# A change to a kernel

A Trainium2 kernel in Tile for eight cores. Each change is traced through the code before it is run; then its result is given, and at the end why.

## The inputs

From the reference program:

~~~python
kernel_name = 'mk_conv_preact_d2_conv_nchw384_ef7619'
~~~

The reference program's inputs, by name, type and shape, before any split over the cores:

~~~text
x: bfloat16 [8, 384, 32, 32]
L0_conv_ln_w: bfloat16 [384]
L0_conv_ln_b: bfloat16 [384]
L0_conv_in_proj_w: bfloat16 [1536, 384]
L0_conv_conv_w: bfloat16 [768, 3]
L0_conv_conv_b: bfloat16 [768]
L0_conv_x_proj_w: bfloat16 [56, 768]
L0_conv_dt_proj_w: bfloat16 [768, 24]
L0_conv_dt_proj_b: bfloat16 [768]
L0_conv_A_log: bfloat16 [768, 16]
L0_conv_D: bfloat16 [768]
L0_conv_out_proj_w: bfloat16 [384, 768]
L0_conv_mlp_w1: bfloat16 [1536, 384]
L0_conv_mlp_b1: bfloat16 [1536]
L0_conv_mlp_w2: bfloat16 [384, 1536]
L0_conv_mlp_b2: bfloat16 [384]
L1_conv_gate_w: bfloat16 [384, 4]
L1_conv_gate_b: bfloat16 [4]
L1_conv_w1: bfloat16 [4, 384, 384]
L1_conv_b1: bfloat16 [4, 384]
L1_conv_w2: bfloat16 [4, 384, 384]
L1_conv_b2: bfloat16 [4, 384]
~~~

## The kernel

This version passes the check below.

~~~python
from contextlib import ExitStack
import ml_dtypes
import numpy as np
import concourse.bass as bass
from concourse import mybir
F32 = mybir.dt.float32
BF = mybir.dt.bfloat16
AF = mybir.ActivationFunctionType
ALU = mybir.AluOpType
AX = mybir.AxisListType
ET = mybir.EngineType
P = 128
CT = 3
DB = 6
NS = 16
HT = 12
L = 1024
TC = 512
NB = TC // P
def input_shard_spec():
    return {"x": (("core_a", "core_b", "hbm"), None, None, None)}
def kernel(tc, ins, outs):
    nc = tc.nc
    out = outs[0]
    with ExitStack() as es:
        es.enter_context(nc.allow_low_precision(reason="bf16 operands"))
        es.enter_context(nc.allow_non_contiguous_dma(reason="small parameter loads"))
        K = Kern(tc, ins, out, es)
        with tc.manual_schedule(engines={ET.PE, ET.Activation, ET.DVE, ET.Pool, ET.SP}):
            K.run()
class Kern:
    ZR = NB * NS * P
    def __init__(self, tc, ins, out, es):
        self.tc, self.nc, self.ins, self.out, self.es = tc, tc.nc, ins, out, es
        self.cp = es.enter_context(tc.tile_pool(name="cp", bufs=1))
        self.ps = es.enter_context(tc.tile_pool(name="ps", bufs=1, space=bass.MemoryType.PSUM))
        self.scanning, self.phase = False, None
        self.dram = es.enter_context(tc.tile_pool(name="dr", bufs=1, space=bass.MemoryType.DRAM))
    def c(self, shape, dt, name, tag=None, bufs=1):
        return self.cp.tile(shape, dt, name=name, tag=tag or name, bufs=bufs)
    def open_banks(self, scanning):
        if self.phase is not None:
            self.phase.close()
        self.phase = self.es.enter_context(ExitStack())
        self.scanning = scanning
        self.pb = self.phase.enter_context(
            self.tc.tile_pool(name="pb%d" % int(scanning) + ("a" if self.turn is None else "b"), bufs=1,
                              space=bass.MemoryType.PSUM)
        )
        self.turn = -1
    turn = None
    def g(self, dt=F32, tag="g"):
        n = 512 if dt == F32 else 1024
        if tag == "g":
            return self.ps.tile([P, n], dt, name="psg", tag="g", bufs=3)
        if tag == "y":
            return self.pb.tile([P, n], dt, name="psy", tag="y", bufs=1)
        if self.scanning:
            return self.pb.tile([P, 2 * n], dt, name="psb", tag="b", bufs=2)
        return self.pb.tile([P, n], dt, name="psb", tag="b", bufs=4)
    def nb(self):
        self.turn = (self.turn + 1) % 7
        return self.g(tag="gb"[self.turn % 2] if self.turn < 6 else "b")
    def act(self, out, in_, func, bias=0.0, scale=1.0):
        return self.nc.scalar.activation(out, in_, func, bias=bias, scale=scale)
    def warm(self, n):
        ps = self.nb()
        for _ in range(n):
            self.nc.tensor.matmul(
                ps[:].rearrange("p (a b) -> p a b", a=4), lhsT=self.ones[:],
                rhs=self.ones[:].unsqueeze(1).to_broadcast([P, 4, P]), start=True, stop=True,
            )
    def run(self):
        self.open_banks(False)
        self.load()
        self.params()
        sc, sh = self.groupnorm1()
        self.layernorm0(sc, sh)
        self.first_chunk(sc, sh)
        self.open_banks(True)
        self.scan_all()
        self.open_banks(False)
        self.tail()
    def load(self):
        nc, ins = self.nc, self.ins
        self.xt = self.c([P, CT, L], BF, "xt")
        xv = ins["x"][0].rearrange("(k p) h w -> p k (h w)", p=P)
        for k in range(CT):
            (nc.sync, nc.scalar, nc.sync)[k].dma_start(out=self.xt[:, k, :], in_=xv[:, k, :])
        nc.scalar.preload_act_table_set("natural_log_exp_and_others")
        grp = (np.arange(384)[:, None] // 12 == np.arange(384)[None, :] // 12)
        gt = nc.inline_tensor(np.ascontiguousarray(grp.astype(ml_dtypes.bfloat16)), name="grpmat")
        self.gmat = self.c([P, CT, 384], BF, "gmat")
        nc.scalar.dma_start(out=self.gmat[:], in_=gt[:, :].rearrange("(k p) c -> p k c", p=P))
        self.w_in = self.c([P, CT, HT * P], BF, "w_in", tag="w_in")
        wi = ins["L0_conv_in_proj_w"]
        nc.sync.dma_start_transpose(self.w_in[:, :, 0:DB * P], wi[0:DB * P, :])
        self.rows = self.c([64, P], BF, "rows")
        r = 0
        self.vec_at = {}
        for name, n in (
            ("L0_conv_ln_w", 3), ("L0_conv_ln_b", 3), ("L0_conv_conv_b", 6), ("L0_conv_dt_proj_b", 6),
            ("L0_conv_D", 6), ("L0_conv_mlp_b1", 12), ("L0_conv_mlp_b2", 3), ("L1_conv_b1", 12),
        ):
            src = ins[name]
            if len(src.shape) == 2:
                src = src.rearrange("e (k p) -> (e k) p", p=P)
            else:
                src = src.rearrange("(k p) -> k p", p=P)
            nc.sync.dma_start(out=self.rows[r:r + n, :], in_=src)
            self.vec_at[name] = r
            r += n
        self.nrows = r
        self.cw = self.c([P, DB, 3], BF, "cw")
        nc.gpsimd.dma_start(out=self.cw[:], in_=ins["L0_conv_conv_w"].rearrange("(j p) k -> p j k", p=P))
        self.nat_x = self.c([56, DB * P], BF, "nat_x", tag="hid", bufs=2)
        nc.gpsimd.dma_start(out=self.nat_x[:], in_=ins["L0_conv_x_proj_w"][:, :])
        self.nat_dt = self.c([P, DB, 24], BF, "nat_dt")
        nc.gpsimd.dma_start(out=self.nat_dt[:], in_=ins["L0_conv_dt_proj_w"].rearrange("(j p) r -> p j r", p=P))
        self.alog = self.c([P, DB, NS], BF, "alog")
        nc.gpsimd.dma_start(out=self.alog[:], in_=ins["L0_conv_A_log"].rearrange("(j p) n -> p j n", p=P))
        nc.sync.dma_start_transpose(self.w_in[:, :, DB * P:], wi[DB * P:, :])
    def late_loads(self):
        nc, ins = self.nc, self.ins
        self.gw = self.c([P, CT, 4], BF, "gw")
        self.gb = self.c([1, 4], BF, "gb")
        self.b2 = self.c([4, 384], BF, "b2")
        self.w_out = self.c([P, DB, 384], BF, "w_out")
        self.w_m1 = self.c([P, CT, HT * P], BF, "w_m1")
        self.w_m2 = self.c([P, HT, 384], BF, "w_m2")
        self.w_e2 = self.c([P, CT, HT * P], BF, "w_e2")
        def small():
            nc.sync.dma_start(out=self.gw[:], in_=ins["L1_conv_gate_w"].rearrange("(k p) e -> p k e", p=P))
            nc.sync.dma_start(out=self.gb[:], in_=ins["L1_conv_gate_b"].rearrange("(a e) -> a e", a=1))
            nc.sync.dma_start(out=self.b2[:], in_=ins["L1_conv_b2"][:, :])
        big = [
            (self.w_out, ins["L0_conv_out_proj_w"][:, :]), (self.w_m1, ins["L0_conv_mlp_w1"][:, :]),
            (self.w_m2, ins["L0_conv_mlp_w2"][:, :]), (self.w_e2, ins["L1_conv_w2"].rearrange("e o d -> (e o) d")),
        ]
        return [small] + [lambda w=w, src=src: nc.sync.dma_start_transpose(w[:], src) for w, src in big]
    def zero_diag(self):
        nc = self.nc
        self.zd = self.dram.tile([P * (self.ZR + 1)], BF, name="zd")
        z = self.c([P, 2048], BF, "zeros", tag="hid", bufs=2)
        nc.gpsimd.memset(z[:], 0.0)
        full = self.zd[0:P * self.ZR].rearrange("(t b r) -> t b r", t=P, b=NB)
        nc.sync.dma_start(out=full, in_=z[:].unsqueeze(1).to_broadcast([P, NB, 2048]))
    def put_diag(self, half=0):
        diag = self.zd[:].rearrange("(t r) -> t r", r=self.ZR + 1)[:, 0:self.ZR]
        diag = diag.rearrange("t (m q) -> t m q", q=P)[:, half * 32:, 0]
        self.nc.sync.dma_start(out=diag, in_=self.bt[:, half:, :, :].rearrange("p h t n -> p (h t n)"))
    def get_diag(self, ch, half, parts=1):
        dg = self.c([P, NB, 8, P], BF, "dg", tag="dg", bufs=3)
        src = self.zd[0:P * self.ZR].rearrange("(t h b n q) -> t h b n q", t=P, h=2, b=NB, n=8)
        self.diag[ch, half] = dg
        m = NB // parts
        return [
            lambda i=i: self.nc.sync.dma_start(
                out=dg[:, i * m:(i + 1) * m, :, :], in_=src[:, half, i * m:(i + 1) * m, :, :]
            )
            for i in range(parts)
        ]
    def get_c(self, ch, half, parts=1):
        cb = self.c([P, 8, TC], BF, "cb", tag="cb", bufs=3)
        self.Cb[ch, half] = cb
        m = 8 // parts
        return [
            lambda i=i: self.nc.sync.dma_start(
                out=cb[:, i * m:(i + 1) * m, :],
                in_=self.cd[ch][half * 8 + i * m:half * 8 + (i + 1) * m, :].partition_broadcast(P),
            )
            for i in range(parts)
        ]
    def load_e1(self):
        self.w_e1 = self.c([P, CT, HT * P], BF, "w_e1", tag="w_in")
        self.nc.sync.dma_start_transpose(self.w_e1[:], self.ins["L1_conv_w1"].rearrange("e d c -> (e d) c"))
    def params(self):
        nc = self.nc
        self.ones = self.c([P, P], BF, "ones")
        nc.gpsimd.memset(self.ones[:], 1.0)
        self.ident = self.c([P, P], BF, "ident")
        nc.gpsimd.affine_select(
            self.ident[:], self.ones[:], pattern=[[1, P]], compare_op=ALU.is_equal, fill=0.0,
            base=0, channel_multiplier=-1,
        )
        self.inv_c = self.c([P, P], BF, "inv_c")
        nc.gpsimd.memset(self.inv_c[:], 1.0 / P)
        self.eps = self.c([P, 1], F32, "eps")
        nc.gpsimd.memset(self.eps[:], 1e-5)
        self.w_x = self.c([P, DB, 64], BF, "w_x")
        nc.gpsimd.memset(self.w_x[:], 0.0)
        self.xtail = self.c([P, DB, 2], BF, "xtail")
        nc.gpsimd.memset(self.xtail[:], 0.0)
        self.st2 = self.c([P, CT, 2, 6], F32, "st2")
        self.state = self.c([P, DB, NS], BF, "state")
        self.dA = [self.c([P, 2, TC], F32, "dA%d" % i) for i in range(5)]
        self.h2 = [self.c([P, 2, TC], BF, "h2_%d" % i) for i in range(4)]
        self.hc = [self.c([P, 2, TC], BF, "hc_%d" % i) for i in range(5)]
        for t in self.dA:
            nc.gpsimd.memset(t[:, :, 0:1], 0.0)
        self.zero_diag()
        self.warm(8)
        self.st1 = self.c([P, CT, 2, 6], F32, "st1")
        for k in range(CT):
            for h in range(2):
                nc.vector.bn_stats(self.st1[:, k, h, :], self.xt[:, k, h * 512:(h + 1) * 512])
    def params2(self):
        nc = self.nc
        pv = self.g(BF)
        nc.tensor.transpose(pv[:, 0:self.nrows], self.rows[0:self.nrows, :], self.ident[0:self.nrows, 0:self.nrows])
        self.vec = self.c([P, 64], F32, "vec")
        nc.vector.tensor_copy(self.vec[:, 0:self.nrows], pv[:, 0:self.nrows])
        def col(name):
            r = self.vec_at[name]
            return lambda k: self.vec[:, r + k:r + k + 1]
        self.v = {n: col(n) for n in self.vec_at}
    def params3(self):
        nc = self.nc
        px = self.g(BF)
        for j in range(DB):
            nc.tensor.transpose(px[:, j * 56:(j + 1) * 56], self.nat_x[:, j * P:(j + 1) * P], self.ident[0:56, 0:56])
        pxv = px[:, 0:DB * 56].rearrange("p (j r) -> p j r", j=DB)
        nc.vector.tensor_copy(self.w_x[:, :, 0:24], pxv[:, :, 0:24])
        nc.vector.tensor_copy(self.w_x[:, :, 32:64], pxv[:, :, 24:56])
        self.w_dt = self.c([24, DB * P], BF, "w_dt")
        pd = self.g(BF)
        for j in range(DB):
            nc.tensor.transpose(pd[0:24, j * P:(j + 1) * P], self.nat_dt[:, j, :], self.ident[:])
        nc.vector.tensor_copy(self.w_dt[:], pd[0:24, 0:DB * P])
        self.A = self.c([P, DB, NS], F32, "A")
        self.act(self.A[:], self.alog[:], AF.Exp)
        nc.gpsimd.tensor_scalar(self.A[:], self.A[:], -1.0, None, op0=ALU.mult)
        self.dconv = self.c([P, DB, 3, P], BF, "dconv")
        cwf = self.c([P, DB, 3], F32, "cwf")
        nc.gpsimd.tensor_copy(cwf[:], self.cw[:])
        nc.gpsimd.affine_select(
            self.dconv[:].rearrange("p j k q -> p (j k) q"),
            cwf[:].rearrange("p j k -> p (j k)").unsqueeze(2).to_broadcast([P, DB * 3, P]),
            pattern=[[0, DB * 3], [1, P]], compare_op=ALU.is_equal, fill=0.0, base=0, channel_multiplier=-1,
        )
        self.dskip = self.c([P, DB, P], BF, "dskip")
        rD = self.vec_at["L0_conv_D"]
        nc.gpsimd.affine_select(
            self.dskip[:], self.vec[:, rD:rD + DB].unsqueeze(2).to_broadcast([P, DB, P]),
            pattern=[[0, DB], [1, P]], compare_op=ALU.is_equal, fill=0.0, base=0, channel_multiplier=-1,
        )
    def gn_affine(self, stats, nm):
        nc = self.nc
        mv = self.c([P, CT, 2], F32, nm + "mv")
        for k in range(CT):
            nc.vector.bn_aggr(mv[:, k, :], stats[:, k, :, :])
        sq = self.c([P, CT, 1], F32, nm + "sq")
        nc.vector.tensor_tensor(sq[:], mv[:, :, 0:1], mv[:, :, 0:1], op=ALU.mult)
        nc.vector.tensor_tensor(mv[:, :, 1:2], mv[:, :, 1:2], sq[:], op=ALU.add)
        mh = self.c([P, CT, 2, 2], BF, nm + "mh")
        nc.vector.tensor_copy(mh[:, :, 0, :], mv[:])
        nc.vector.tensor_tensor(mh[:, :, 1, :], mv[:], mh[:, :, 0, :], op=ALU.subtract)
        pg = self.g(tag="y")
        for ko in range(CT):
            ks = [(k, i) for k in range(CT) if abs(k - ko) <= 1 for i in range(2)]
            for i, (k, part) in enumerate(ks):
                nc.tensor.matmul(
                    pg[:, ko * 2:ko * 2 + 2], lhsT=self.gmat[:, k, ko * P:(ko + 1) * P], rhs=mh[:, k, part, :],
                    start=(i == 0), stop=(i == len(ks) - 1),
                )
        gm = self.c([P, CT, 2], F32, nm + "gm")
        nc.vector.tensor_scalar(
            gm[:], pg[:, 0:CT * 2].rearrange("p (k s) -> p k s", s=2), 1.0 / 12.0, None, op0=ALU.mult
        )
        nc.vector.tensor_tensor(sq[:], gm[:, :, 0:1], gm[:, :, 0:1], op=ALU.mult)
        var = self.c([P, CT], F32, nm + "var")
        nc.vector.tensor_tensor(var[:].unsqueeze(2), gm[:, :, 1:2], sq[:], op=ALU.subtract)
        nc.vector.tensor_scalar(var[:], var[:], 0.0, 1e-5, op0=ALU.max, op1=ALU.add)
        sc = self.c([P, CT], F32, nm + "sc")
        self.act(sc[:], var[:], AF.Ln)
        self.act(sc[:], sc[:], AF.Exp, scale=-0.5)
        sh = self.c([P, CT], F32, nm + "sh")
        nc.vector.scalar_tensor_tensor(
            sh[:].unsqueeze(2), gm[:, :, 0:1], -1.0, sc[:].unsqueeze(2), op0=ALU.mult, op1=ALU.mult
        )
        return sc, sh
    def groupnorm1(self):
        r = self.gn_affine(self.st1, "g1")
        self.xn = self.c([P, CT, L], BF, "xn")
        return r
    def ln_norm(self, h, sc, sh):
        s = slice(h * 512, (h + 1) * 512)
        for k in range(CT):
            self.nc.vector.tensor_scalar(
                self.xn[:, k, s], self.xt[:, k, s], sc[:, k:k + 1], sh[:, k:k + 1], op0=ALU.mult, op1=ALU.add
            )
        pm = self.g(tag="y")
        for k in range(CT):
            self.nc.tensor.matmul(pm[:], lhsT=self.inv_c[:], rhs=self.xn[:, k, s], start=(k == 0), stop=(k == 2))
        return pm
    def ln_center(self, h, k, pm, sq, pool):
        s = slice(h * 512, (h + 1) * 512)
        d = self.c([P, 512], BF, "lnd", tag="yg", bufs=6)
        self.nc.vector.scalar_tensor_tensor(
            d[:], pm[:], -1.0 / 3.0, self.xn[:, k, s], op0=ALU.mult, op1=ALU.add
        )
        if pool is None:
            pass
        elif pool:
            self.nc.gpsimd.tensor_tensor(sq[:, k, :], d[:], d[:], op=ALU.mult)
        else:
            self.act(sq[:, k, :], d[:], AF.Square)
        return d
    def ln_var(self, sq, tag="y"):
        pe = self.g(tag=tag)
        for k in range(CT):
            self.nc.tensor.matmul(pe[:], lhsT=self.inv_c[:], rhs=sq[:, k, :], start=(k == 0), stop=(k == 2))
        return pe
    def ln_rstd(self, pe):
        v = self.c([P, 512], F32, "lnv", tag="hid", bufs=2)
        self.act(v[:], pe[:], AF.Ln, bias=self.eps[:], scale=1.0 / 3.0)
        rs = self.c([P, 512], BF, "lnr", tag="yg", bufs=6)
        self.act(rs[:], v[:], AF.Exp, scale=-0.5)
        return rs
    def ln_out(self, h, ds, rs, act=False):
        s = slice(h * 512, (h + 1) * 512)
        nc = self.nc
        for k in range(CT):
            nc.vector.tensor_tensor(ds[k][:], ds[k][:], rs[:], op=ALU.mult)
            w, b = self.v["L0_conv_ln_w"](k), self.v["L0_conv_ln_b"](k)
            if act:
                self.act(self.xn[:, k, s], ds[k][:], AF.Identity, bias=b, scale=w)
            else:
                nc.vector.tensor_scalar(self.xn[:, k, s], ds[k][:], w, b, op0=ALU.mult, op1=ALU.add)
    def layernorm0(self, sc, sh):
        sq = self.c([P, CT, 512], BF, "xsq", tag="scr", bufs=1)
        self.warm(8)
        pm = self.ln_norm(0, sc, sh)
        self.warm(6)
        ds = [self.ln_center(0, k, pm, sq, False) for k in range(CT)]
        pe = self.ln_var(sq)
        self.params2()
        self.warm(7)
        rs = self.ln_rstd(pe)
        self.ln_out(0, ds, rs)
        self.params3()
    def first_chunk(self, sc, sh):
        nc = self.nc
        self.xc, self.dt, self.uT, self.diag, self.Cb, self.zs, self.cd, self.box, self.yg = ({} for _ in range(9))
        xms = []
        pss = [self.nb() for j in range(3)]
        for k in range(CT):
            for j in range(3):
                nc.tensor.matmul(
                    pss[j][:], lhsT=self.w_in[:, k, j * P:(j + 1) * P], rhs=self.xn[:, k, 0:TC],
                    start=(k == 0), stop=(k == CT - 1),
                )
        for j in range(DB):
            if j < 3:
                ps = pss[j]
            else:
                ps = self.nb()
                self.mm3(ps, self.w_in, j * P, 0)
            xm = self.c([P, TC + 2], BF, "xm0", tag=("xm", "u")[j % 2], bufs=3)
            nc.gpsimd.tensor_copy(xm[:, 0:2], self.xtail[:, j, :])
            if j % 2:
                nc.vector.tensor_copy(xm[:, 2:TC + 2], ps[:])
            else:
                self.act(xm[:, 2:TC + 2], ps[:], AF.Copy)
            nc.gpsimd.tensor_copy(self.xtail[:, j, :], xm[:, TC:TC + 2])
            xms.append(xm)
        for j in range(DB):
            ps = self.nb()
            for k in range(3):
                nc.tensor.matmul(ps[:], lhsT=self.dconv[:, j, k, :], rhs=xms[j][:, k:k + TC], start=(k == 0), stop=(k == 2))
            xc = self.c([P, TC], BF, "xc", tag="xc", bufs=8)
            self.act(xc[:], ps[:], AF.Silu, bias=self.v["L0_conv_conv_b"](j))
            self.xc[0, j] = xc
        sq1 = self.c([P, CT, 512], BF, "xsq", tag="scr", bufs=1)
        self.dbc_unit(0, nc.vector.tensor_copy)
        pm1 = self.ln_norm(1, sc, sh)
        self.bt_unit(0, nc.vector.tensor_copy, put=1)
        self.dt_mm(0, range(3))
        cbs = self.get_c(0, 0, 2) + self.get_c(0, 1)
        cbs[0]()
        dg = self.c([P, NB, 8, P], BF, "dg", tag="dg", bufs=3)
        self.diag[0, 0] = dg
        for i0 in (0, 4):
            for tb in range(NB):
                nc.gpsimd.affine_select(
                    dg[:, tb, i0:i0 + 4, :], self.bt[:, 0, tb, i0:i0 + 4].unsqueeze(2).to_broadcast([P, 4, P]),
                    pattern=[[0, 4], [1, P]], compare_op=ALU.is_equal, fill=0.0, base=0, channel_multiplier=-1,
                )
        self.u_unit(0, 0, nc.vector, pe=True)
        nc.scalar.preload_act_table_set("natural_log_exp_and_others")
        cbs[1]()
        self.get_diag(0, 1)[0]()
        cbs[2]()
        self.u_unit(0, 1, nc.vector)
        self.u_unit(0, 2, nc.vector)
        ds1 = [self.ln_center(1, k, pm1, sq1, None) for k in range(CT)]
        box = {}
        def squares():
            for k in range(CT):
                self.act(sq1[:, k, :], ds1[k][:], AF.Square)
        def var():
            box["pe"] = self.ln_var(sq1, "g")
        def rstd():
            box["rs"] = self.ln_rstd(box["pe"])
        self.ln1 = [squares, var, rstd, lambda: self.ln_out(1, ds1, box["rs"], act=True)]
    def dt_mm(self, ch, js):
        for j in js:
            self.dt_part(ch, j)
        self.dt_evac(ch, js)
    def dt_part(self, ch, j):
        ps = self.g()
        self.nc.tensor.matmul(ps[:], lhsT=self.w_dt[:, j * P:(j + 1) * P], rhs=self.dbc[0:24, :], start=True, stop=True)
        self.box["dt", j] = ps
    def dt_evac(self, ch, js):
        for j in js:
            dt = self.c([P, TC], BF, "dt", tag="dt", bufs=5)
            self.act(dt[:], self.box["dt", j][:], AF.Softplus, bias=self.v["L0_conv_dt_proj_b"](j))
            self.dt[ch, j] = dt
    def u_unit(self, ch, j, eng, pe=False):
        nc = self.nc
        u = self.c([P, TC + 2], BF, "u", tag="u", bufs=3)
        eng.tensor_tensor(u[:, 0:TC], self.dt[ch, j][:], self.xc[ch, j][:], op=ALU.mult)
        uT = self.c([P, NB, P], BF, "uT", tag="uT", bufs=5)
        if pe:
            pt = self.g(BF)
            for tb in range(NB):
                nc.tensor.transpose(pt[:, tb * P:(tb + 1) * P], u[:, tb * P:(tb + 1) * P], self.ident[:])
            nc.vector.tensor_copy(uT[:], pt[:, 0:NB * P].rearrange("p (t d) -> p t d", t=NB))
        else:
            nc.sync.dma_start_transpose(uT[:], u[:, 0:TC])
        self.uT[ch, j] = uT
    def dbc_unit(self, ch, evac):
        self.dbc_part(ch, range(DB))
        self.dbc_evac(ch, evac)
    def dbc_part(self, ch, js):
        if js[0] == 0:
            self.box["dbc"] = self.nb() if ch == 0 else self.g()
        for j in js:
            self.nc.tensor.matmul(
                self.box["dbc"][0:64, :], lhsT=self.w_x[:, j, :], rhs=self.xc[ch, j][:], start=(j == 0), stop=(j == DB - 1)
            )
    def dbc_evac(self, ch, evac):
        dbc = self.c([64, TC], BF, "dbc", tag="dbc", bufs=1)
        evac(dbc[:], self.box["dbc"][0:64, :])
        self.dbc = dbc
        cd = self.dram.tile([NS, TC], BF, name="cd%d" % ch)
        self.nc.sync.dma_start(out=cd[:, :], in_=dbc[48:64, :])
        self.cd[ch] = cd
    def bt_unit(self, ch, evac, put=0):
        self.bt_part()
        self.bt_evac(evac, put)
    def bt_part(self):
        pb = self.box["bt"] = self.g(BF)
        for tb in range(NB):
            self.nc.tensor.transpose(
                pb[:, tb * NS:(tb + 1) * NS], self.dbc[32:48, tb * P:(tb + 1) * P], self.ident[32:48, 32:48]
            )
    def bt_evac(self, evac, put=0):
        bt = self.c([P, 2, NB, 8], BF, "bt", tag="bt", bufs=1)
        evac(
            bt[:].rearrange("p h t n -> p t h n"),
            self.box["bt"][:, 0:NB * NS].rearrange("p (t h n) -> p t h n", t=NB, h=2),
        )
        self.bt = bt
        self.put_diag(put)
    def mm3(self, ps, w, col0, ch):
        for k in range(CT):
            self.nc.tensor.matmul(
                ps[:], lhsT=w[:, k, col0:col0 + P], rhs=self.xn[:, k, ch * TC:(ch + 1) * TC],
                start=(k == 0), stop=(k == CT - 1),
            )
    def z_part(self, ch, j):
        ps = self.box["z", j] = self.g()
        self.mm3(ps, self.w_in, (DB + j) * P, ch)
    def z_evac(self, ch, js):
        for j in js:
            zs = self.c([P, TC], BF, "zs", tag="zs", bufs=6)
            self.act(zs[:], self.box["z", j][:], AF.Silu)
            self.zs[ch, j] = zs
    def xm_part(self, ch, j):
        ps = self.box["xm", j] = self.g()
        self.mm3(ps, self.w_in, j * P, ch)
    def xm_evac(self, ch, js):
        for j in js:
            xm = self.c([P, TC + 2], BF, "xm", tag="xm", bufs=3)
            self.act(xm[:, 0:2], self.xtail[:, j, :], AF.Copy)
            self.act(xm[:, 2:TC + 2], self.box["xm", j][:], AF.Copy)
            self.box["xms", j] = xm
    def conv_part(self, ch, j):
        ps = self.box["cv", j] = self.g()
        xm = self.box["xms", j]
        for k in range(3):
            self.nc.tensor.matmul(ps[:], lhsT=self.dconv[:, j, k, :], rhs=xm[:, k:k + TC], start=(k == 0), stop=(k == 2))
    def conv_evac(self, ch, js):
        for j in js:
            xc = self.c([P, TC], BF, "xc", tag="xc", bufs=8)
            self.act(xc[:], self.box["cv", j][:], AF.Silu, bias=self.v["L0_conv_conv_b"](j))
            self.xc[ch, j] = xc
    def plan(self):
        at, early = {}, {}
        nc = self.nc
        act_work = ("z_evac", "dt_evac", "xm_evac", "conv_evac", "dbc_evac", "bt_evac", "o_evac", "m1_evac")
        def put(s, f, *a):
            if f.__name__ in act_work or s in (1, 7, 10) or (f == self.inject and a[1] == 1):
                early.setdefault(s // 2, []).append(lambda: f(*a))
            else:
                at.setdefault(s, []).append(lambda: f(*a))
        def group(s, part, evac, ch, js, lag=2, **kw):
            for i, j in enumerate(js):
                put(s + i, part, ch, j)
            put(s + len(js) - 1 + lag, evac, ch, js)
        A, B = (0, 1, 2), (3, 4, 5)
        copy = lambda o, i: self.act(o, i, AF.Copy)
        for s, u in zip((1, 4, 7, 10), self.ln1):
            put(s, u)
        group(13, self.z_part, self.z_evac, 0, A)
        for j in B:
            put(20, self.dt_part, 0, j)
        put(23, self.dt_evac, 0, B)
        for i, j in enumerate(B):
            put(26 + 3 * i, self.u_unit, 0, j, nc.gpsimd)
        for s, u in zip((12, 30, 40, 50, 66), self.late_loads()):
            put(s, u)
        group(31, self.z_part, self.z_evac, 0, B)
        group(38, self.xm_part, self.xm_evac, 1, A)
        group(44, self.conv_part, self.conv_evac, 1, A)
        group(50, self.xm_part, self.xm_evac, 1, B)
        group(56, self.conv_part, self.conv_evac, 1, B)
        put(62, self.dbc_part, 1, range(3)); put(63, self.dbc_part, 1, range(3, 6))
        put(65, self.dbc_evac, 1, copy)
        put(67, self.bt_part)
        for j in A:
            put(67, self.dt_part, 1, j)
        put(68, self.bt_evac, copy)
        put(70, self.dt_evac, 1, A)
        for i, j in enumerate(A):
            put(72 + 3 * i, self.u_unit, 1, j, nc.gpsimd)
        def fetch(half, kind, i):
            if i == 0:
                self.box["f", kind] = (self.get_diag if kind == 0 else self.get_c)(1, half, 2)
            self.box["f", kind][i]()
        for s, half in ((73, 0), (90, 1)):
            for i in range(4):
                put(s + 2 * i, fetch, half, i % 2, i // 2)
        group(84, self.z_part, self.z_evac, 1, A)
        for k in range(CT):
            put(105 + 2 * k, self.o_part, 0, k, range(3))
            put(106 + 2 * k, self.o_part, 0, k, range(3, 6))
            put(108 + 2 * k, self.o_evac, 0, k)
        for j in B:
            put(113, self.dt_part, 1, j)
        put(115, self.dt_evac, 1, B)
        for i, j in enumerate(B):
            put(117 + 3 * i, self.u_unit, 1, j, nc.gpsimd)
        group(121, self.z_part, self.z_evac, 1, B)
        put(127, self.load_e1)
        for i in range(4):
            group(129 + 8 * i, self.m1_part, self.m1_evac, 0, range(3 * i, 3 * i + 3))
        for k in range(CT):
            for i in range(3):
                put(160 + 5 * k + i, self.m2_part, 0, k, range(4 * i, 4 * i + 4))
            put(164 + 5 * k, self.m2_fin, 0, k)
        for db in range(DB):
            put(96 + 16 * db - 12, self.inject, db, 0)
            put(96 + 16 * db - 10, self.inject, db, 1)
            put(96 + 16 * db - 9, self.inject, db, 2)
        for k in range(CT):
            put(176 + k, self.o_part, 1, k, range(4))
            put(185 + k, self.o_part, 1, k, range(4, 5))
        return at, early
    def inject(self, db, part):
        nc = self.nc
        if part == 0:
            d0 = self.box["d0"] = self.c([P, 1], F32, "d0", bufs=2)
            nc.gpsimd.tensor_copy(d0[:], self.dt[1, db][:, 0:1])
        elif part == 1:
            e0 = self.box["e0"] = self.c([P, NS], F32, "e0", bufs=2)
            self.act(e0[:], self.A[:, db, :], AF.Exp, scale=self.box["d0"][:, 0:1])
        else:
            v = self.c([P, NS], BF, "vinj", bufs=2)
            nc.gpsimd.tensor_tensor(v[:], self.box["e0"][:], self.state[:, db, :], op=ALU.mult)
            self.vinj[db] = v
    def scan_all(self):
        nc = self.nc
        pairs = [(ch, db, n) for ch in range(2) for db in range(DB) for n in range(0, NS, 2)]
        LEAD, LAG = 4, 4
        yps, self.vinj = {}, {}
        pend = []
        at, early = self.plan()
        def emit_exp(p):
            ch, db, n = pairs[p]
            for i in range(2):
                self.act(
                    self.dA[p % 5][:, i, 1:], self.dt[ch, db][:, 1:], AF.Exp, scale=self.A[:, db, n + i:n + i + 1]
                )
        def side(s):
            for u in at.get(s, ()):
                u()
        def input_pair(p):
            ch, db, n = pairs[p]
            pb = pbs[p] = self.g(tag="b")
            for i in range(2):
                for tb in reversed(range(NB)):
                    o = i * TC + tb * P
                    nc.tensor.matmul(
                        pb[:, o:o + P], lhsT=self.uT[ch, db][:, tb, :],
                        rhs=self.diag[ch, n // 8][:, tb, (n + i) % 8, :], start=True, stop=(ch == 0 or tb > 0),
                    )
                if ch:
                    nc.tensor.matmul(
                        pb[:, i * TC:i * TC + 1], lhsT=self.ident[:], rhs=self.vinj[db][:, n + i:n + i + 1],
                        start=False, stop=True,
                    )
        for p in range(LEAD):
            emit_exp(p)
        pbs = {}
        input_pair(0)
        for p, (ch, db, n) in enumerate(pairs):
            for u in early.get(p, ()):
                u()
            if p + LEAD < len(pairs):
                emit_exp(p + LEAD)
            if p + 1 < len(pairs):
                input_pair(p + 1)
            pb = pbs.pop(p)
            h2 = self.h2[p % 4]
            nc.vector.tensor_tensor_scan(
                h2[:].rearrange("p a t -> p (a t)"), self.dA[p % 5][:].rearrange("p a t -> p (a t)"), pb[:],
                initial=0.0, op0=ALU.mult, op1=ALU.add,
            )
            hc = self.hc[p % 5]
            (nc.vector if p == len(pairs) - 1 else nc.gpsimd).tensor_tensor(
                hc[:], h2[:], self.Cb[ch, n // 8][:, n % 8:n % 8 + 2, :], op=ALU.mult
            )
            pend.append((ch, db, n, hc))
            if ch == 0:
                nc.sync.dma_start(out=self.state[:, db, n:n + 2], in_=h2[:, :, TC - 1])
            if p >= LAG:
                self.sum_pair(pend.pop(0), yps)
            side(2 * p)
            side(2 * p + 1)
        for p in pend:
            self.sum_pair(p, yps)
    def sum_pair(self, item, yps):
        nc = self.nc
        ch, db, n, hc = item
        if n == 0:
            yp = self.g(tag="y")
            yps[ch, db] = yp
            nc.tensor.matmul(yp[:], lhsT=self.dskip[:, db, :], rhs=self.xc[ch, db][:], start=True, stop=False)
        yp = yps[ch, db]
        for i in range(2):
            nc.tensor.matmul(yp[:], lhsT=self.ident[:], rhs=hc[:, i, :], start=False, stop=(n == NS - 2 and i == 1))
        if n == NS - 2:
            yg = self.c([P, TC], BF, "yg", tag="yg", bufs=6)
            nc.vector.tensor_tensor(yg[:], yp[:], self.zs[ch, db][:], op=ALU.mult)
            self.yg[ch, db] = yg
    def o_part(self, ch, k, dbs):
        if dbs[0] == 0:
            self.box["o", k] = self.g()
        for db in dbs:
            self.nc.tensor.matmul(
                self.box["o", k][:], lhsT=self.w_out[:, db, k * P:(k + 1) * P], rhs=self.yg[ch, db][:],
                start=(db == 0), stop=(db == DB - 1),
            )
    def o_evac(self, ch, k, vector=False):
        if k == 0:
            self.t1 = self.c([P, CT, TC], BF, "t1", tag="scr", bufs=1)
        if vector:
            self.nc.vector.tensor_copy(self.t1[:, k, :], self.box["o", k][:])
        else:
            self.act(self.t1[:, k, :], self.box["o", k][:], AF.Copy)
    def m1_part(self, ch, h):
        ps = self.box["m1", h] = self.nb() if ch else self.g()
        for k in range(CT):
            self.nc.tensor.matmul(
                ps[:], lhsT=self.w_m1[:, k, h * P:(h + 1) * P], rhs=self.t1[:, k, :], start=(k == 0), stop=(k == CT - 1)
            )
    def m1_evac(self, ch, hs):
        for h in hs:
            if h % 6 == 0:
                self.box["hid", h // 6] = self.c([P, 6, TC], BF, "hid", tag="hid", bufs=2)
            self.act(
                self.box["hid", h // 6][:, h % 6, :], self.box["m1", h][:], AF.Gelu, bias=self.v["L0_conv_mlp_b1"](h)
            )
    def m2_part(self, ch, k, hs):
        if hs[0] == 0:
            self.box["m2", k] = self.nb() if ch else self.g()
        for h in hs:
            self.nc.tensor.matmul(
                self.box["m2", k][:], lhsT=self.w_m2[:, h, k * P:(k + 1) * P], rhs=self.box["hid", h // 6][:, h % 6, :],
                start=(h == 0), stop=(h == HT - 1),
            )
    def m2_fin(self, ch, k):
        s = slice(ch * TC, (ch + 1) * TC)
        self.nc.vector.scalar_tensor_tensor(
            self.xt[:, k, s], self.box["m2", k][:], self.v["L0_conv_mlp_b2"](k), self.xt[:, k, s], op0=ALU.add, op1=ALU.add
        )
        self.nc.vector.bn_stats(self.st2[:, k, ch, :], self.xt[:, k, s])
    def mlp_last(self):
        for k in range(CT):
            self.o_part(1, k, range(DB - 1, DB))
        for k in range(CT):
            self.o_evac(1, k, k == 1)
        for h in range(HT):
            self.m1_part(1, h)
            self.m1_evac(1, (h,))
        self.nc.scalar.preload_act_table_set("natural_log_exp_and_others")
        self.m2_part(1, 0, range(9))
        self.m2_part(1, 1, range(9))
        for k in range(2):
            self.m2_part(1, k, range(9, HT))
            self.m2_fin(1, k)
        self.m2_part(1, 2, range(HT))
        self.m2_fin(1, 2)
    def tail(self):
        nc, tc = self.nc, self.tc
        self.mlp_last()
        self.warm(10)
        sc, sh = self.gn_affine(self.st2, "g2")
        self.warm(8)
        xn = self.xn
        for h in range(2):
            hs = slice(h * TC, (h + 1) * TC)
            for k in range(CT):
                if k == 2:
                    self.act(xn[:, k, hs], self.xt[:, k, hs], AF.Identity, bias=sh[:, k:k + 1], scale=sc[:, k:k + 1])
                else:
                    nc.vector.tensor_scalar(
                        xn[:, k, hs], self.xt[:, k, hs], sc[:, k:k + 1], sh[:, k:k + 1], op0=ALU.mult, op1=ALU.add
                    )
        NT = L // P
        pg = self.g(tag="y")
        for tb in range(NT):
            for k in range(CT):
                nc.tensor.matmul(
                    pg[:, tb * 4:tb * 4 + 4], lhsT=xn[:, k, tb * P:(tb + 1) * P], rhs=self.gw[:, k, :],
                    start=(k == 0), stop=False,
                )
            nc.tensor.matmul(pg[:, tb * 4:tb * 4 + 4], lhsT=self.ones[0:1, :], rhs=self.gb[:], start=False, stop=True)
        hds = {}
        for i in range(2):
            hds[0, i] = self.c([P, 6, TC], BF, "hd", tag="dg", bufs=3)
            hds[1, i] = self.c([P, 6, TC], BF, "hd", tag="hid", bufs=2)
        hd = lambda h, e, d: hds[h, e // 2][:, (e % 2) * 3 + d, :]
        def layer1(h, es):
            for e in es:
                for d in range(CT):
                    ps = self.nb()
                    for k in range(CT):
                        nc.tensor.matmul(
                            ps[:], lhsT=self.w_e1[:, k, (e * CT + d) * P:(e * CT + d + 1) * P],
                            rhs=xn[:, k, h * TC:(h + 1) * TC], start=(k == 0), stop=(k == CT - 1),
                        )
                    self.act(hd(h, e, d), ps[:], AF.Relu, bias=self.v["L1_conv_b1"](e * CT + d))
        t3 = lambda nm: self.c([P, NT, 4], F32, nm)
        t2 = lambda nm: self.c([P, NT], F32, nm)
        bc = lambda a: a[:].unsqueeze(2).to_broadcast([P, NT, 4])
        sco, m = t3("sco"), t2("gmx")
        pgv = pg[:, 0:NT * 4].rearrange("p (t e) -> p t e", e=4)
        nc.vector.reduce_max(m[:], pgv, axis=AX.X)
        nc.vector.tensor_tensor(sco[:], pgv, bc(m), op=ALU.subtract)
        self.act(sco[:], sco[:], AF.Exp)
        layer1(0, range(1))
        sm = t2("gsum")
        nc.vector.reduce_sum(sm[:], sco[:], axis=AX.X)
        nc.vector.reciprocal(sm[:], sm[:])
        nc.vector.tensor_tensor(sco[:], sco[:], bc(sm), op=ALU.mult)
        rank = self.c([P, NT, 4], F32, "rank")
        for e in range(4):
            nc.vector.memset(rank[:, :, e:e + 1], 4.0 - e)
        oh = self.c([P, NT, 2, 4], F32, "oh")
        v = [t2("v1"), t2("v2")]
        key, km = t3("key"), t2("km")
        for i in range(2):
            nc.vector.reduce_max(v[i][:], sco[:], axis=AX.X)
            nc.vector.tensor_tensor(key[:], sco[:], bc(v[i]), op=ALU.is_equal)
            nc.vector.tensor_tensor(key[:], key[:], rank[:], op=ALU.mult)
            nc.vector.reduce_max(km[:], key[:], axis=AX.X)
            nc.vector.tensor_tensor(oh[:, :, i, :], key[:], bc(km), op=ALU.is_equal)
            if i == 0:
                nc.vector.scalar_tensor_tensor(
                    sco[:], oh[:, :, 0, :], -4.0, sco[:], op0=ALU.mult, op1=ALU.add
                )
        w1 = t2("w1")
        nc.vector.tensor_tensor(w1[:], v[1][:], v[0][:], op=ALU.subtract)
        self.act(w1[:], w1[:], AF.Exp)
        nc.vector.tensor_scalar(w1[:], w1[:], 1.0, None, op0=ALU.add)
        nc.vector.reciprocal(w1[:], w1[:])
        w1b = self.c([P, NT], BF, "w1b")
        nc.vector.tensor_copy(w1b[:], w1[:])
        layer1(0, range(1, 2))
        anyt = self.c([P, 8], BF, "anyt")
        nc.vector.reduce_max(anyt[:], oh[:].rearrange("p t i e -> p (i e) t"), axis=AX.X)
        pa = self.g(tag="y")
        nc.tensor.matmul(pa[0:1, 0:8], lhsT=self.ones[:, 0:1], rhs=anyt[:], start=True, stop=True)
        w1bc = self.h2[0][:].rearrange("p a t -> p (a t)")
        pws = []
        for h in range(2):
            pw = self.nb()
            for i in range(4):
                nc.tensor.matmul(
                    pw[:, i * P:(i + 1) * P], lhsT=w1b[:, h * 4 + i:h * 4 + i + 1].to_broadcast([P, P]),
                    rhs=self.ident[:], start=True, stop=True,
                )
            pws.append(pw)
        mine = self.c([1, 8], F32, "mine")
        nc.vector.tensor_scalar(mine[:], pa[0:1, 0:8], 1.0, None, op0=ALU.min)
        allf = self.c([1, 8, 8], F32, "allf")
        with tc.collective(replica_groups=[list(range(8))], shared_outs=[allf[:]], sems=1) as cc:
            (recv,) = cc.sems
            inc = cc.remote_dma_broadcast_einops(allf[:], mine[:], remote_sem=recv, repeat="R p f -> S p R f")
            cc.wait_inc(recv, inc, acquire=[allf[:]])
        for h in range(2):
            nc.vector.tensor_copy(w1bc[:, h * 512:(h + 1) * 512], pws[h][:])
        layer1(0, range(2, 3))
        fl = self.c([1, 8], BF, "fl")
        nc.vector.reduce_max(fl[:], allf[:].rearrange("p r f -> p f r"), axis=AX.X)
        pf = self.g(tag="y")
        nc.tensor.matmul(pf[:, 0:8], lhsT=self.ones[0:1, :], rhs=fl[:], start=True, stop=True)
        p1 = self.c([P, 4], F32, "p1")
        nc.vector.tensor_copy(p1[:], pf[:, 4:8])
        pd = self.c([P, 4], F32, "pd")
        nc.vector.tensor_tensor(pd[:], pf[:, 0:4], p1[:], op=ALU.subtract)
        cT = self.c([P, NT, 4], BF, "cT")
        tmp = t3("ctmp")
        nc.vector.tensor_tensor(tmp[:], bc(w1), pd[:].unsqueeze(1).to_broadcast([P, NT, 4]), op=ALU.mult)
        nc.vector.tensor_tensor(cT[:], tmp[:], p1[:].unsqueeze(1).to_broadcast([P, NT, 4]), op=ALU.add)
        layer1(0, range(3, 4))
        ce = self.h2[1][0:4].rearrange("p a t -> p (a t)")
        for h in range(2):
            pc = self.nb()
            for i in range(4):
                nc.tensor.matmul(
                    pc[0:4, i * P:(i + 1) * P], lhsT=cT[:, h * 4 + i, :], rhs=self.ident[:], start=True, stop=True
                )
            self.act(ce[:, h * 512:(h + 1) * 512], pc[0:4, :], AF.Copy)
        cbc = []
        for e in range(4):
            t = self.hc[e][:].rearrange("p a t -> p (a t)")
            nc.vector.tensor_scalar(t[:], w1bc[:], pd[:, e:e + 1], p1[:, e:e + 1], op0=ALU.mult, op1=ALU.add)
            cbc.append(t)
        def scale(h, es):
            for e in es:
                for d in range(CT):
                    nc.vector.tensor_tensor(hd(h, e, d), hd(h, e, d), cbc[e][:, h * TC:(h + 1) * TC], op=ALU.mult)
        res = self.xt
        every = [self.c([P, 8, TC], BF, "every", tag=t, bufs=b)
                 for t, b in (("cb", 3), ("cb", 3), ("cb", 3), ("dg", 3), ("w_m1", 1), ("w_m2", 1))]
        layer1(1, range(2))
        scale(0, range(4))
        with tc.collective(replica_groups=[list(range(8))], shared_outs=[e[:] for e in every], sems=6) as cc:
            for h in range(2):
                s = slice(h * TC, (h + 1) * TC)
                for k in range(CT):
                    ps = self.nb()
                    nc.tensor.matmul(ps[:], lhsT=self.b2[:, k * P:(k + 1) * P], rhs=ce[:, s], start=True, stop=False)
                    for e in range(4):
                        for d in range(CT):
                            nc.tensor.matmul(
                                ps[:], lhsT=self.w_e2[:, d, (e * CT + k) * P:(e * CT + k + 1) * P], rhs=hd(h, e, d),
                                start=False, stop=(e == 3 and d == CT - 1),
                            )
                    nc.vector.tensor_tensor(res[:, k, s], ps[:], self.xt[:, k, s], op=ALU.add)
                    i = h * CT + k
                    inc = cc.remote_dma_broadcast_einops(
                        every[i][:], res[:, k, s], remote_sem=cc.sems[i], repeat="R p f -> S p R f"
                    )
                    cc.wait_inc(cc.sems[i], inc, acquire=[every[i][:]])
                    nc.sync.dma_start(
                        out=self.out[:, k * P:(k + 1) * P].rearrange("r p h w -> p r (h w)")[:, :, s], in_=every[i][:]
                    )
                if h == 0:
                    layer1(1, range(2, 4))
                    scale(1, range(4))
~~~

## The check

Each version is built for the chip and then run in the instruction-level simulator with its race detector on. The run must end, and the outputs must be finite and agree with the reference within bounds. A version can fail by a data race, a semaphore race, a deadlock, NaN or inf, wrong values, a read of memory that it has not written, or a refusal by the build. The simulator fills memory that was never written with NaN and refuses most reads of bytes that still belong to an earlier tile. Tile gives a tile its slot at its first write; tiles of one tag take their slots in the order in which the code first writes them, while other ready work may be reordered; a deadlock over slots is found when the kernel is built.

## Change 1, to the kernel above

~~~diff
--- before.py
+++ after.py
@@ -3,6 +3,7 @@
 import numpy as np
 import concourse.bass as bass
 from concourse import mybir
+from concourse.libnrt import PhysicalAddress, get_dma_mask_from_physical, logical_to_physical_core_id
 F32 = mybir.dt.float32
 BF = mybir.dt.bfloat16
 AF = mybir.ActivationFunctionType
@@ -847,29 +848,41 @@
         res = self.xt
         every = [self.c([P, 8, TC], BF, "every", tag=t, bufs=b)
                  for t, b in (("cb", 3), ("cb", 3), ("cb", 3), ("dg", 3), ("w_m1", 1), ("w_m2", 1))]
+        pieces = [(h, k) for h in range(2) for k in range(CT)]
+        outp = lambda k: self.out[:, k * P:(k + 1) * P].rearrange("r p h w -> p r (h w)")
         layer1(1, range(2))
         scale(0, range(4))
+        for h, k in pieces:
+            s = slice(h * TC, (h + 1) * TC)
+            ps = self.nb()
+            nc.tensor.matmul(ps[:], lhsT=self.b2[:, k * P:(k + 1) * P], rhs=ce[:, s], start=True, stop=False)
+            for e in range(4):
+                for d in range(CT):
+                    nc.tensor.matmul(
+                        ps[:], lhsT=self.w_e2[:, d, (e * CT + k) * P:(e * CT + k + 1) * P], rhs=hd(h, e, d),
+                        start=False, stop=(e == 3 and d == CT - 1),
+                    )
+            nc.vector.tensor_tensor(res[:, k, s], ps[:], self.xt[:, k, s], op=ALU.add)
+            nc.sync.dma_start(out=outp(k)[:, 0, s], in_=res[:, k, s])
+            if (h, k) == (0, CT - 1):
+                layer1(1, range(2, 4))
+                scale(1, range(4))
         with tc.collective(replica_groups=[list(range(8))], shared_outs=[e[:] for e in every], sems=6) as cc:
-            for h in range(2):
-                s = slice(h * TC, (h + 1) * TC)
-                for k in range(CT):
-                    ps = self.nb()
-                    nc.tensor.matmul(ps[:], lhsT=self.b2[:, k * P:(k + 1) * P], rhs=ce[:, s], start=True, stop=False)
-                    for e in range(4):
-                        for d in range(CT):
-                            nc.tensor.matmul(
-                                ps[:], lhsT=self.w_e2[:, d, (e * CT + k) * P:(e * CT + k + 1) * P], rhs=hd(h, e, d),
-                                start=False, stop=(e == 3 and d == CT - 1),
-                            )
-                    nc.vector.tensor_tensor(res[:, k, s], ps[:], self.xt[:, k, s], op=ALU.add)
-                    i = h * CT + k
-                    inc = cc.remote_dma_broadcast_einops(
-                        every[i][:], res[:, k, s], remote_sem=cc.sems[i], repeat="R p f -> S p R f"
-                    )
-                    cc.wait_inc(cc.sems[i], inc, acquire=[every[i][:]])
-                    nc.sync.dma_start(
-                        out=self.out[:, k * P:(k + 1) * P].rearrange("r p h w -> p r (h w)")[:, :, s], in_=every[i][:]
-                    )
-                if h == 0:
-                    layer1(1, range(2, 4))
-                    scale(1, range(4))
+            for arm in tc.SwitchCoreId([ET.Pool, ET.SP]):
+                first = arm.logical - arm.logical % 8
+                rank = arm.logical - first
+                phys = [logical_to_physical_core_id(first + r, arm.node_id_4) for r in range(8)]
+                if rank:
+                    root = PhysicalAddress.from_phys(phys[0], node_id=arm.node_id_4)
+                    for i, (h, k) in enumerate(pieces):
+                        cc.remote_dma(
+                            every[i][:, rank, :], res[:, k, h * TC:(h + 1) * TC], remote_sem=cc.sems[i],
+                            pid=root.pnc, routing_id=root.rid,
+                            dma_engine_mask=get_dma_mask_from_physical(arm.pa.phys, phys[0]),
+                        )
+                else:
+                    cc.wait_entry_barrier(synchronizes=[e[:] for e in every])
+                    inc = sum(get_dma_mask_from_physical(q, phys[0]).bit_count() for q in phys[1:])
+                    for i, (h, k) in enumerate(pieces):
+                        cc.wait_inc(cc.sems[i], inc, acquire=[every[i][:]])
+                        nc.sync.dma_start(out=outp(k)[:, 1:, h * TC:(h + 1) * TC], in_=every[i][:, 1:, :])
~~~

### Trace

**Step 1. The diff in order.**
- The import adds three names from `concourse.libnrt`.
- `pieces` lists (0,0), (0,1), (0,2), (1,0), (1,1), (1,2). `outp(k)` views `out` as [128, 8, 1024] for channel block k.
- The second expert matmul loop moves ahead of the collective. It uses the `nb()` banks, `w_e2`, `b2`, `ce`, `hd`, and `res`, which is `xt`. Each piece gains an SP DMA into row 0 of the local `out`.
- The broadcasts are removed. A `tc.SwitchCoreId([ET.Pool, ET.SP])` gives ranks 1 to 7 six `remote_dma` calls each. Rank 0 gets one entry barrier, six waits and six stores of rows 1 to 7.
- The tags, shapes and `sems=6` are unchanged.

**Step 2. Matmul loop and banks.** Does the move change the order of `nb()` calls or the data they use? The earlier order was h=0 with k=0,1,2, then `layer1(1, range(2, 4))`, then `scale(1, range(4))`, then h=1. The new loop reaches (0,2) at `(h, k) == (0, CT - 1)`, runs the same two calls, and goes on to (1,0). Each piece has one `b2` matmul with `start=True` and twelve more, the last with `stop=True` at e=3, d=2. The 2 KiB bank is read by the DVE add, and Tile orders that pair. Values and bank turns are the same as before.

**Step 3. In-place add and its readers.** `res[:, k, s]` and `self.xt[:, k, s]` are the same bytes, read and written element by element by one instruction. New readers are the SP store `out=outp(k)[:, 0, s], in_=res[:, k, s]` and the remote sends. No later line writes `xt`, so only read-after-write must hold. The store is an ordinary traced access, ordered by Tile. The send names `res[:, k, h * TC:(h + 1) * TC]` as its source, the same tile the removed broadcast read in the same role.

**Step 4. Shapes and DRAM ranges.** `outp(k)[:, 0, s]` is [128, 512], matching `res[:, k, s]`. `outp(k)[:, 1:, ...]` is [128, 7, 512], matching `every[i][:, 1:, :]`. All are BF, provided `out` is BF, as in the earlier store from `every`. Rows 0 and 1 to 7 are disjoint, so the two stores on the root cannot collide. DMA reads SBUF and writes DRAM, which is legal from SP.

**Step 5. Slots of `every`.** The six tiles need three `cb`, one `dg`, one `w_m1` and one `w_m2`. `hds[0, 0]` and `hds[0, 1]` occupy two of the three `dg` slots, so `every[3]` fits the third after the last scan `dg` dies. `w_m1` and `w_m2` were last read in `mlp_last`. Opening the collective after the whole loop only delays the claim, and nothing in the loop waits for it. No slot cycle appears.

**Step 6. Are root bytes read before being written?** Root reads rows 1 to 7. Rank r writes `every[i][:, rank, :]`, and ranks 1 to 7 cover exactly those rows. Row 0 is never written and never read, since the store slices `1:`. On ranks 1 to 7, `every` is never read. For piece 0, a middle piece 3 and the last piece 5, i agrees on both sides because both use `enumerate(pieces)`.

**Step 7. Semaphore counts.** Sender r uses `get_dma_mask_from_physical(arm.pa.phys, phys[0])`. Root sums the popcount of that function over `phys[1:]` with the same destination. If `arm.pa.phys` equals `phys[rank]`, the seven masks are the same masks. The DMA page of the Trainium skill describes one increment per participating engine for a local DMA's semaphore. For `remote_dma` with a mask, the printed lines do not show the increment, and the body is left out. The code's sum is consistent with one per masked engine. Could a partial sum meet the wait? Each `sems[i]` has a single wait for the total of all seven senders, and six separate semaphores keep pieces apart. No early pass is possible if the count is right.

**Step 8. Remote writes against old contents.** Could a sender reach root while its `cb` slot is still scan data? The collective lists `shared_outs=[e[:] for e in every]`, the same declaration the broadcasts used, and root adds `cc.wait_entry_barrier(synchronizes=[e[:] for e in every])`. Whether `remote_dma` on the sender waits for peers' readiness is inside the collective and not printed. The root call is the one needed because that arm issues no send of its own. Within what is printed, entry is declared on every core outside the switch.

**Step 9. Engines within arms.** The arms hold sends, waits and SP stores. The switch names Pool and SP, both in the `manual_schedule` set. The compute engines have no work inside or after it. Which of the two carries `wait_inc` is not printed, but the acquire names `every[i][:]`, which the SP store then reads. The arm is selected by logical core, so ranks 1 to 7 skip the root waits and the root has no send to block on. No circular wait follows: senders depend on entry, root depends on senders.

**Step 10. Outputs on the other cores.** Before, every core stored all eight rows. Now ranks 1 to 7 store only their own result, into row 0 of their own `out`, leaving rows 1 to 7 unwritten. If the check compares every core, it meets NaN and a wrong row 0. If it takes the output from the first core, nothing is lost: root row 0 is its own shard and rows 1 to 7 are the shards of ranks 1 to 7. The printed lines give a shard spec only for the input, and do not settle which core is compared. Could `out` be one memory shared by all cores? Then eight row-0 stores would collide; the earlier version had all eight cores write the full tensor, so `out` is likely per core. The root-only gather with explicit `rank` arms shows a design around a single consumer.

**Step 11. Rank to batch row.** The broadcast pattern `"R p f -> S p R f"` placed source rank R at position R. The new `every[i][:, rank, :]` uses `arm.logical - first`, with `first` the multiple of eight below it. The positions agree.

**Step 12. Weighing.** The worst exposure is the unwritten output on ranks 1 to 7, followed by the hidden increment of `remote_dma` against the popcount, which would hang if the awaited sum is too high. Neither is shown to fail by the printed lines. The riskiest new access is the root's read of `every[i][:, 1:, :]`, closed by `cc.wait_inc(cc.sems[i], inc, acquire=[every[i][:]])`. The forecast is a pass, with real doubt over which cores' outputs are compared.

Verdict before the run: it passes the check (chance of passing: 62 in 100).

### Result

The version passed the check.

## Why change 1 passed

A near version read memory that it had not written, or went out of bounds:

~~~text
concourse.bass_interp.WorkerFailure: Worker process crashed during simulation: 2 (exit code 1), 3 (exit code 1), 4 (exit code 1), 8 (exit code 1)
Worker 2 raised RuntimeError: Attempt to read data for sbuf tensor every_2948 (id: 222) accessed memory that's potentially conflicting with
- cb_434 (line 41, id: 77)
(The other workers' errors are in this exception's `raised`, and on stderr.)
~~~

From that version to this one:

~~~diff
--- before.py
+++ after.py
@@ -869,5 +869,5 @@
                 scale(1, range(4))
         with tc.collective(replica_groups=[list(range(8))], shared_outs=[e[:] for e in every], sems=6) as cc:
-            for arm in tc.SwitchCoreId([ET.Pool]):
+            for arm in tc.SwitchCoreId([ET.Pool, ET.SP]):
                 first = arm.logical - arm.logical % 8
                 rank = arm.logical - first
@@ -884,6 +884,5 @@
                     cc.wait_entry_barrier(synchronizes=[e[:] for e in every])
                     inc = sum(get_dma_mask_from_physical(q, phys[0]).bit_count() for q in phys[1:])
-                    for i in range(len(pieces)):
+                    for i, (h, k) in enumerate(pieces):
                         cc.wait_inc(cc.sems[i], inc, acquire=[every[i][:]])
-            for i, (h, k) in enumerate(pieces):
-                nc.sync.dma_start(out=outp(k)[:, 1:, h * TC:(h + 1) * TC], in_=every[i][:, 1:, :])
+                        nc.sync.dma_start(out=outp(k)[:, 1:, h * TC:(h + 1) * TC], in_=every[i][:, 1:, :])
~~~

The gather leaves data in `every` on rank 0 only: each sender writes `every[i][:, rank, :]` towards `root`, and no line writes `every` on ranks 1 to 7. The easiest break is therefore a read of `every` on another core.

The near version had it. Its store `out=outp(k)[:, 1:, h * TC:(h + 1) * TC], in_=every[i][:, 1:, :]` stood after the `SwitchCoreId` loop, so all eight cores ran it. The counts do not protect there: a dependent after the join waits for the largest total over the arms, and the join pads the other arms up to it. Non-root cores thus pass the wait without data. Worker 2 then read `every_2948` over bytes still belonging to `cb_434`, which fits the `cb` tag that three `every` tiles share. The link from those workers to non-root ranks is likely; the message does not print ranks.

Here the store sits in the `else` arm, after `cc.wait_inc(cc.sems[i], inc, acquire=[every[i][:]])`, and `ET.SP` joins the switch, so SP takes part in the arms. On rank 0, `wait_inc` executes nothing itself; its `acquire` makes the store wait for that arm's count. Rows 1 to 7 are what ranks 1 to 7 send, and row 0 is excluded by `1:`. The deciding rules are the settled ones on `wait_inc` and arms, with the simulator's refusal in the message.

The trace in hindsight. One premise proves false, though nothing turned on it: step 9 left open which of Pool and SP carries `wait_inc`, but by default no engine does, since the call only declares a count that later accesses of the `acquire` buffers wait for. Step 6 decided it: "On ranks 1 to 7, `every` is never read", together with root's slice `1:`. Step 12 credited `wait_inc`, which orders the root's read; the arm placement it passed over is what keeps the other seven cores from reading.

Step 7 left the increment of `remote_dma` open, and step 8 left a sender's wait for peers open; both rested on lines not printed. Step 10 guessed that `out` is per core and that the design has a single consumer. The pass shows that the unwritten rows on ranks 1 to 7 are not faulted and the run ended, so the counts were met in the simulator. No chip run is shown.

To carry over. When a broadcast becomes a gather to one core, check that every read of the receive buffer sits inside that core's arm, because a wait after the join can be met on cores that received nothing.
